# A change to a kernel

A Trainium2 kernel in raw Bass. Each change is traced through the code before it is run; then its result is given, and at the end why.

## The inputs

From the reference program:

~~~python
kernel_name = 'mk_adaln_d1_jaxref_r4_d2d41f'
~~~

The reference program's inputs, by name, type and shape:

~~~text
L0_attn_X: float32 [4, 512, 512]
L0_attn_W_in: float32 [512, 1536]
L0_attn_b_in: float32 [1536]
L0_attn_W_out: float32 [512, 512]
L0_attn_b_out: float32 [512]
L0_attn_gamma: float32 [512]
L0_attn_beta: float32 [512]
L0_ffn_W_up: float32 [512, 512]
L0_ffn_W_down: float32 [512, 512]
L0_ffn_W_gate: float32 [8, 512]
L0_ffn_W_expert: float32 [512, 512]
L0_c: float32 [4, 512]
L0_wmod: float32 [512, 3072]
~~~

## The kernel

This version passes the check below. Parts that the changes do not touch are left out, as marked.

~~~python
import concourse.bass as bass
from concourse import mybir
from contextlib import ExitStack
P = 128
B, S, D = 4, 512, 512
NT = S // P
NC = D // P
ROT = D // 4
NE = 8
NCOMP = 6
EPS = 1e-5
MIN_GATE = 0.25
IDENTITY_WEIGHT = 0.5
COL_GAMMA, COL_BETA, COL_BQ, COL_C, COL_WG = 0, NC, 2 * NC, 3 * NC, 3 * NC + NC * B
COLS = COL_WG + NC * NE
# ... lines 16 to 23 stand in the diff
T_BANKS = (6, 7)
SUM_BANK = 6
SMALL_BANK = 7
def build(nc, X, cols, ident, rot, w, wmod, brow, out):
# ... lines 28 to 38 left out
    with ctx:
        def sb(name, shape, dt=f32):
            return ctx.enter_context(nc.sbuf_tensor(name, shape, dt))
        def sem(name):
            return ctx.enter_context(nc.semaphore(name))
# ... lines 44 to 49 left out
        g_hi = sb("g_hi", [P, NC, S], f32r)
        g_lo = sb("g_lo", [P, NC, S], f32r)
        xs = sb("xs", [P, B * NT * D])
        hb = sb("hb", [P, 2, NT, D])
# ... lines 54 to 56 left out
        gate_bc = sb("gate_bc", [P, B * D])
# ... lines 58 to 60 left out
        v_sb = sb("v_sb", [P, 2, D])
# ... lines 62 to 110 left out
        ps = ctx.enter_context(nc.psum_tensor("ps", [P, 8, 512], f32))
        col_in = sem("col_in")
        const_in = sem("const_in")
# ... lines 114 to 119 left out
        row_out = sem("row_out")
        ca_in = sem("ca_in")
        ga_in = sem("ga_in")
# ... lines 123 to 134 left out
        wlo_out = sem("wlo_out")
# ... lines 136 to 138 left out
        gate_out = sem("gate_out")
# ... lines 140 to 142 left out
        afold = sem("afold")
# ... lines 144 to 150 left out
        z_s = sem("z_s")
        t_ps, t_full, t_his, t_los = (sem(n) for n in ("t_ps", "t_full", "t_his", "t_los"))
        base_s = sem("base_s")
        xsum_s = sem("xsum_s")
        xmn_s = sem("xmn_s")
        kv_ps, kb_s, kv_sb = sem("kv_ps"), sem("kb_s"), sem("kv_sb")
        nsq_s, rnm_s, wgt_s = sem("nsq_s"), sem("rnm_s"), sem("wgt_s")
# ... lines 158 to 166 stand in the diff
        e_ps, es_s = sem("e_ps"), sem("es_s")
        d_ps, d_y, out_s = sem("d_ps"), sem("d_y"), sem("out_s")
# ... lines 169 to 172 left out
        def wait(eng, s, v):
            if v > 0:
                eng.wait_ge(s, v)
        def tok(b, t):
            return slice((b * NT + t) * D, (b * NT + t + 1) * D)
        def x_slot(b):
# ... lines 179 to 193 stand in the diff
        W_ORDER = (WK, WV, WQ, WO, WUP, WEXP, WDOWN)
        w_raw = (stage[:, 0, :], stage[:, 1, :], x_slot(2), stage[:, 0, :], stage[:, 1, :], stage[:, 0, :], stage[:, 1, :])
        @block.sync
        def _(sp):
# ... lines 198 to 204 left out
            sp.dma_start(gate_bc[:], wmod[4]).then_inc(wm_in[4], 16)
# ... lines 206 to 216 left out
            sp.dma_start(mod_rows[ROW_CA], rows[:, 0, :]).then_inc(row_out, 16)
            sp.dma_start(mod_rows[ROW_SA], rows[:, 1, :]).then_inc(row_out, 16)
            sp.wait_ge(mod_sb, 5)
            sp.dma_start(mod_rows[ROW_GA], gate_rows[:, 0, :]).then_inc(gate_out, 16)
            sp.dma_start(mod_rows[ROW_GB], gate_rows[:, 1, :]).then_inc(gate_out, 16)
            sp.dma_start(bkv_bc[:].rearrange("p a d -> p (a d)"), brow[0:1, 0:2 * D].to_broadcast([P, 2 * D])).then_inc(const_in, 16)
            sp.dma_start(rot_sb[:], rot).then_inc(const_in, 16)
            sp.dma_start(bo_bc[:], brow[0:1, 2 * D:3 * D].to_broadcast([P, D])).then_inc(const_in, 16)
# ... lines 225 to 227 left out
            def load_modulation(b):
                sp.wait_ge(h1_s, b * NT)
# ... lines 230 to 237 stand in the diff
            sp.wait_ge(row_out, 32)
            load_modulation(1)
            sp.wait_ge(gate_out, 32)
            for b in range(B):
                sp.dma_start(gate_bc[:, b * D:(b + 1) * D],
                             mod_rows[ROW_GA, b:b + 1, :].to_broadcast([P, D])).then_inc(ga_in, 16)
# ... lines 244 to 251 left out
            sp.wait_ge(wlo_out, NC)
# ... lines 253 to 268 left out
        def _(pool):
            def power(dst, src, n, s):
                nc.gpsimd.tensor_tensor(dst, src, expo[:, 0:n], ALU.pow).then_inc(s, 1)
            def rstd_x(g):
                pool.wait_ge(xve_s, g + 1)
                power(xrs[:], xve[:], NT, xrs_s)
            def rstd_h(g, t0, n):
                pool.wait_ge(hve_s, g * NT + t0 + n)
                wait(pool, z_s, g * NT)
                nc.gpsimd.tensor_tensor(hrs[:, t0:t0 + n], hve[:, t0:t0 + n], expo[:, 0:n], ALU.pow).then_inc(hrs_s, n)
# ... lines 279 to 283 left out
            def weight(b, t):
                n = b * NT + t
                pool.wait_ge(nsq_s, n * 2 + 2)
                wait(pool, wgt_s, n - 1)
                power(rnm[:, t % 2, :], nsq[:, t % 2, :], 2, rnm_s)
                pool.wait_ge(rnm_s, n + 1)
# ... lines 290 to 353 stand in the diff
            rstd_x(0)
            rstd_h(0, 0, 2)
# ... lines 356 to 366 stand in the diff
        @block.scalar
        def _(act):
            def split_hi(i):
                act.wait_ge(w_in[i], 16)
                if i in (4, 5):
                    act.wait_ge(kv_ps, B * NT)
                if i == 6:
                    act.wait_ge(q_ps, B * NC)
                nc.scalar.activation(w_hi[:, W_ORDER[i]].rearrange("p k n -> p (k n)"), w_raw[i], ACT.Copy).then_inc(whi, 1)
# ... lines 376 to 382 stand in the diff
                    nc.scalar.activation(sqj[:], src, ACT.Square,
                                         accum_out=nsq[:, t % 2, i:i + 1]).then_inc(nsq_s, 1)
# ... lines 385 to 387 left out
            def x_sums(g):
                act.wait_ge(x_in, g * 16 + 16)
                for t in range(NT):
                    wait(act, xsum_s, (g - 2) * 2 * NT + t)
                    nc.scalar.activation(xjunk[:], xs[:, tok(g, t)], ACT.Identity,
                                         accum_out=xsum[:, t:t + 1]).then_inc(xsum_s, 1)
            def x_squares(g):
                act.wait_ge(xmn_s, g - 1)
                for t in range(NT):
                    act.wait_ge(xsum_s, (g - 2) * 2 * NT + NT + t)
                    nc.scalar.activation(xjunk[:], xs[:, tok(g, t)], ACT.Square, bias=xmn[:, t:t + 1],
                                         accum_out=xss[:, t:t + 1]).then_inc(xsum_s, 1)
            def normalise_x(g):
                wait(act, t_ps, g * NC)
                act.wait_ge(xnm_s, g + 1)
                for t in range(NT):
                    nc.scalar.activation(z[:, t, :], xs[:, tok(g, t)], ACT.Identity, bias=xnm[:, t:t + 1],
                                         scale=xrs[:, t:t + 1]).then_inc(xn_s, 1)
            def normalise(g, t0, n):
                act.wait_ge(hnm_s, g * NT + t0 + n)
                if t0 == 0:
                    wait(act, t_ps, g * NC)
                for t in range(t0, t0 + n):
                    src = h_row_of(g, t) if g < B else xs[:, tok(g - B, t)]
                    nc.scalar.activation(z[:, t, :], src, ACT.Identity, bias=hnm[:, t:t + 1],
                                         scale=hrs[:, t:t + 1]).then_inc(z_s, 1)
            def t_evac(g, c):
# ... lines 415 to 425 left out
            def q_evac(b, c):
                n = b * NC + c
                act.wait_ge(q_ps, n + 1)
                if c == 0:
                    act.wait_ge(ab_sb, b + 1)
                whole = ps[:, Q_BANKS[c], :]
                nc.scalar.activation(whole, whole, ACT.Identity,
                                     bias=ab_col[:, c:c + 1], scale=a_col[:, c:c + 1]).then_inc(q_full, 1)
                act.wait_ge(q_full, n + 1)
                nc.scalar.activation(g_hi[:, c, :], whole, ACT.Copy).then_inc(q_his, 1)
            def u_evac(b, c):
                act.wait_ge(u_ps, b * NC + c + 1)
                nc.scalar.activation(g_hi[:, c, :], ps[:, U_BANKS[c % 2], :], ACT.Relu).then_inc(u_his, 1)
            def e_evac(b, t):
# ... lines 440 to 444 left out
                else:
# ... lines 446 to 481 stand in the diff
            nc.scalar.activation(sc_t[:, 0, :], col[:, COL_C:COL_C + NC * B], ACT.Exp, scale=-1.0).then_inc(c_exp, 1)
            nc.scalar.activation(wg_r[:, :, 0:NE], col[:, COL_WG:COLS].rearrange("p (k e) -> p k e", k=NC),
                                 ACT.Copy).then_inc(wg_hi_s, 1)
            normalise_x(0)
            normalise(0, 0, 2)
            normalise(0, 2, 2)
            act.wait_ge(mod_ps, 5)
            nc.scalar.activation(gate_abs, ps[0:B, 4:6, :], ACT.Abs, scale=2.0).then_inc(g2_s, 1)
            for c in range(NC):
                split_hi_k(c)
# ... lines 492 to 498 stand in the diff
                act.wait_ge(lg_ps, b + 1)
                nc.scalar.activation(lgt, ps[0:2 * NE, SMALL_BANK, :], ACT.Copy).then_inc(lg_t, 1)
# ... lines 501 to 505 left out
                if not last:
                    normalise(b + B + 1, 0, NT)
                for c in range(NC):
                    if not last:
                        t_evac(b + B + 1, c)
                    if c % 2 or last:
                        e_evac(b, c // 2 if not last else c)
# ... lines 513 to 521 stand in the diff
        @block.vector
        def _(dve):
            v = nc.vector
            def split_lo(i):
                dve.wait_ge(whi, 4)
                r = W_ORDER[i]
                v.tensor_tensor(w_lo[:, r].rearrange("p k n -> p (k n)"), w_raw[i],
                                w_hi[:, r].rearrange("p k n -> p (k n)").bitcast(f32), ALU.subtract).then_inc(wlo, 1)
            def split_lo_out(k):
                dve.wait_ge(whi, 2)
                v.tensor_tensor(w_lo[:, WO, k, :], w_raw[3][:, k * D:(k + 1) * D],
                                w_hi[:, WO, k, :].bitcast(f32), ALU.subtract).then_inc(wlo_out, 1)
            def x_stats(g):
                dve.wait_ge(x_in, g * 16 + 16)
                for t in range(NT):
                    v.bn_stats(xst[:, t, :], xs[:, tok(g, t)]).then_inc(xst_s, 1)
            def x_aggr(g):
                for t in range(NT):
                    dve.wait_ge(xst_s, g * NT + t + 1)
                    v.bn_aggr(xmv[:, t, :], xst[:, t, :]).then_inc(xmv_s, 1)
                dve.wait_ge(xmv_s, g * NT + NT)
                v.tensor_scalar(xve[:], xmv[:, :, 1], EPS, None, ALU.add).then_inc(xve_s, 1)
            def x_mean(g):
                dve.wait_ge(xsum_s, (g - 2) * 2 * NT + NT)
                v.tensor_scalar(xmn[:], xsum[:], -1.0 / D, None, ALU.mult).then_inc(xmn_s, 1)
            def x_var(g):
                dve.wait_ge(xsum_s, (g - 1) * 2 * NT)
                v.tensor_scalar(xve[:], xss[:], 1.0 / D, EPS, ALU.mult, ALU.add).then_inc(xve_s, 1)
            def x_shift(g):
                dve.wait_ge(xrs_s, g + 1)
                wait(dve, xn_s, g * NT)
                if g < 2:
                    v.scalar_tensor_tensor(xnm[:], xmv[:, :, 0], -1.0, xrs[:], ALU.mult, ALU.mult).then_inc(xnm_s, 1)
                else:
                    dve.wait_ge(xmn_s, g - 1)
                    v.tensor_tensor(xnm[:], xmn[:], xrs[:], ALU.mult).then_inc(xnm_s, 1)
            def h_row(g, t):
                n = g * NT + t
                h = h_row_of(g, t)
                if g == 0:
                    dve.wait_ge(scaled0_s, t + 1)
                    v.tensor_tensor(h, h, ps[:, 3, :], ALU.add).then_inc(h1_s, 1)
                else:
# ... lines 565 to 567 left out
                    v.tensor_tensor(h, h, sa_bc[:], ALU.add).then_inc(h1_s, 1)
            def h_stats(g, t):
                dve.wait_ge(h1_s, g * NT + t + 1)
# ... lines 571 to 578 stand in the diff
                    dve.wait_ge(hst_s, g * NT + t + 1)
                    v.bn_aggr(hmv[:, t, :], hst[:, t, :]).then_inc(hmv_s, 1)
                dve.wait_ge(hmv_s, g * NT + t0 + n)
                v.tensor_scalar(hve[:, t0:t0 + n], hmv[:, t0:t0 + n, 1], EPS, None, ALU.add).then_inc(hve_s, n)
            def h_shift(g, t0, n):
                dve.wait_ge(hrs_s, g * NT + t0 + n)
                v.scalar_tensor_tensor(hnm[:, t0:t0 + n], hmv[:, t0:t0 + n, 0], -1.0, hrs[:, t0:t0 + n],
                                       ALU.mult, ALU.mult).then_inc(hnm_s, n)
            def t_split(g, c):
                dve.wait_ge(t_his, g * NC + c + 1)
                v.tensor_tensor(t_lo[:, g % 2, c, :], ps[:, T_BANKS[c % 2], :], t_hi[:, g % 2, c, :].bitcast(f32),
# ... lines 590 to 603 stand in the diff
                v.tensor_tensor(cross[:, ROT:2 * ROT], k[:, ROT:2 * ROT], val[:, 0:ROT], ALU.mult).then_inc(kcross, 1)
                wait(dve, kacc, n)
                v.tensor_tensor(prod[:, 0:D], k, val, ALU.mult).then_inc(kprod, 1)
                dve.wait_ge(kcross, n * 2 + 2)
                v.tensor_tensor(prod[:, D + ROT:D + 2 * ROT], cross[:, 0:ROT], cross[:, ROT:2 * ROT],
                                ALU.add).then_inc(krot, 1)
                dve.wait_ge(kprod, n + 1)
                v.tensor_tensor(prod[:, D:D + ROT], prod[:, 0:ROT], prod[:, ROT:2 * ROT], ALU.subtract).then_inc(krot, 1)
                dve.wait_ge(krot, n * 3 + 2)
                v.tensor_tensor(prod[:, D:D + 2 * ROT], prod[:, D:D + 2 * ROT], rot_sb[:, t, :],
                                ALU.mult).then_inc(krot, 1)
            def kv_sum(b, t):
# ... lines 616 to 618 left out
                if t == 0:
                    wait(dve, a_ps, b)
                    v.tensor_scalar(acc[:], prod[:], wgt[:, 0:1], None, ALU.mult).then_inc(kacc, 1)
                else:
                    dve.wait_ge(kacc, n)
                    v.scalar_tensor_tensor(acc[:], prod[:], wgt[:, t % 2:t % 2 + 1], acc[:],
                                           ALU.mult, ALU.add).then_inc(kacc, 1)
            def a_pairs(b):
                dve.wait_ge(kacc, b * NT + NT)
                blocks = acc[:].rearrange("p (g i r) -> p g i r", g=3, i=2)
                v.tensor_tensor(fold, blocks[:, 0:3:2, 0, :], blocks[:, 0:3:2, 1, :], ALU.add).then_inc(afold, 1)
                dve.wait_ge(afold, b * 3 + 1)
                v.tensor_tensor(pair[:, 0, :], fold[:, 0, :], fold[:, 1, :], ALU.add).then_inc(afold, 1)
                v.tensor_tensor(pair[:, 1, :], fold[:, 0, :], fold[:, 1, :], ALU.subtract).then_inc(afold, 1)
            def a_evac(b):
                dve.wait_ge(a_ps, b + 1)
                v.tensor_scalar(a_col[:], ps[:, SUM_BANK, 0:NC], 1.0 - IDENTITY_WEIGHT, IDENTITY_WEIGHT,
                                ALU.mult, ALU.add).then_inc(a_sb, 1)
                dve.wait_ge(a_sb, b + 1)
                v.tensor_tensor(ab_col[:], a_col[:], col[:, COL_BQ:COL_BQ + NC], ALU.mult).then_inc(ab_sb, 1)
            def q_split(b, c):
# ... lines 640 to 733 stand in the diff
            v.memset(expo[:], -0.5).then_inc(cst, 1)
            dve.wait_ge(c_exp, 1)
            v.tensor_scalar(sc_t[:, 1, :], sc_t[:, 0, :], 1.0, None, ALU.add).then_inc(c_steps, 1)
# ... lines 737 to 739 left out
            v.tensor_tensor(sc[:], sc_t[:, 2, :], col[:, COL_C:COL_C + NC * B], ALU.mult).then_inc(c_steps, 1)
# ... lines 741 to 743 left out
            x_stats(0)
            x_aggr(0)
            dve.wait_ge(mod_ps, 1)
            v.tensor_scalar(rows[:, 0, :], ps[0:B, 0, :], 1.0, None, ALU.add).then_inc(mod_sb, 1)
            x_shift(0)
            dve.wait_ge(mod_ps, 2)
            v.tensor_copy(rows[:, 1, :], ps[0:B, 1, :]).then_inc(mod_sb, 1)
            def scale_row0(t):
                dve.wait_ge(bc_ps, 1)
                dve.wait_ge(xn_s, t + 1)
                v.tensor_tensor(h_row_of(0, t), z[:, t, :], ps[:, 2, :], ALU.mult).then_inc(scaled0_s, 1)
# ... lines 755 to 771 left out
            v.tensor_scalar(cb_col[:].rearrange("p (b c) -> p c b", c=NC),
                            ps[:, 0, 0:NC * B].rearrange("p (c b) -> p c b", c=NC), 1.0, None, ALU.add).then_inc(mod_sb, 1)
            h_shift(0, 2, 2)
# ... lines 775 to 782 left out
            v.tensor_scalar(sign, ps[0:B, 4:6, :], 0.0, 0.5, ALU.is_ge, ALU.subtract).then_inc(mod_sb, 1)
            dve.wait_ge(mod_sb, 4)
            v.scalar_tensor_tensor(gate_rows, gate_abs, 2 * MIN_GATE, sign, ALU.max, ALU.mult).then_inc(mod_sb, 1)
            t_split(0, 0)
            split_v(1)
            dve.wait_ge(mod_ps, 6)
            v.tensor_copy(sb_col[:].rearrange("p (b c) -> p c b", c=NC),
                          ps[:, 1, 0:NC * B].rearrange("p (c b) -> p c b", c=NC)).then_inc(mod_sb, 1)
            t_split(0, 1)
# ... lines 792 to 801 stand in the diff
                dve.wait_ge(lg_s, b * 2 + 1)
                v.tensor_tensor(lg[:], lg2[:, :, 0:NE], lg2[:, :, NE:2 * NE], ALU.add).then_inc(lg_s, 1)
# ... lines 804 to 809 left out
            def routing_sum(b):
                dve.wait_ge(ex_s, b + 1)
                v.tensor_tensor(tsum[:], tex[:, :, 0], tex[:, :, 1], ALU.add).then_inc(lg_sum, 1)
# ... lines 813 to 815 left out
                v.tensor_tensor(trw[:], tex[:], trec[:].rearrange("p (t o) -> p t o", o=1).to_broadcast([P, NT, 2]),
                                ALU.mult).then_inc(lg_sum, 1)
                dve.wait_ge(lg_sum, b * 3 + 3)
                v.tensor_tensor(rsum[:], trw[:, :, 0], trw[:, :, 1], ALU.add).then_inc(rsum_s, 1)
            def u_split(b, c):
                dve.wait_ge(u_his, b * NC + c + 1)
                v.scalar_tensor_tensor(g_lo[:, c, :], ps[:, U_BANKS[c % 2], :], 0.0, g_hi[:, c, :].bitcast(f32),
# ... lines 823 to 847 left out
            def ffn(b):
                last = b == B - 1
                for c in range(NC):
# ... lines 851 to 853 left out
                    if 0 < b < B - 1:
                        x2_rows(b + B + 1, c)
                    if c == 1:
                        routing_sum(b)
                if 0 < b < B - 1:
                    h_aggr(b + B + 1, 0, NT)
                    h_shift(b + B + 1, 0, NT)
                dve.wait_ge(gb_in[b], 16)
                for c in range(NC):
                    if not last:
                        t_split(b + B + 1, c)
# ... lines 865 to 870 left out
                    d_evac(b, 3)
# ... lines 872 to 886 stand in the diff
        def _(pe):
            mm = nc.tensor.matmul
            def three(dst, l_hi, l_lo, r_hi, r_lo, start, stop):
                mm(dst, l_hi, r_hi, start=start, stop=False)
                mm(dst, l_hi, r_lo, start=False, stop=False)
                return mm(dst, l_lo, r_hi, start=False, stop=stop)
            def mod_row(bank, src, sems):
                for k in range(NC):
                    pe.wait_ge(sems[k % len(sems)], 16)
                    last = mm(ps[0:B, bank, :], sc[:, k * B:(k + 1) * B], src[:, k * D:(k + 1) * D],
                              start=(k == 0), stop=(k == NC - 1))
                last.then_inc(mod_ps, 1)
            def mod_col(bank, src, s):
                pe.wait_ge(s, 16)
                for c in range(NC):
                    for k in range(NC):
                        last = mm(ps[:, bank, c * B:(c + 1) * B], src[:, k * D + c * P:k * D + (c + 1) * P],
                                  sc[:, k * B:(k + 1) * B], start=(k == 0), stop=(k == NC - 1))
                last.then_inc(mod_ps, 1)
# ... lines 906 to 923 stand in the diff
                    lo, hi = t_lo[:, b % 2, k, t * P:(t + 1) * P], t_hi[:, b % 2, k, t * P:(t + 1) * P]
                    for bank, r, split in zip(banks, (WK, WV), (wlo_k, wlo_v)):
                        if t == 0:
                            pe.wait_ge(split, k + 1)
                        last = three(ps[:, bank, :], hi, lo, w_hi[:, r, k, :], w_lo[:, r, k, :], k == 0, k == NC - 1)
                last.then_inc(kv_ps, 1)
            def feature_chunk(g, bank, r, c, s):
                for k in range(NC):
                    last = three(ps[:, bank, :], w_hi[:, r, k, c * P:(c + 1) * P], w_lo[:, r, k, c * P:(c + 1) * P],
                                 t_hi[:, g % 2, k, :], t_lo[:, g % 2, k, :], k == 0, k == NC - 1)
# ... lines 934 to 940 stand in the diff
                mm(a[:, 2:3], acc[:, 2 * P:3 * P], half[:, 0:1], start=True, stop=True)
                mm(a[:, 3:4], acc[:, 3 * P:4 * P], half[:, 0:1], start=True, stop=True).then_inc(a_ps, 1)
            def out_rows_of(b):
                for t in range(NT):
                    for k in range(NC):
# ... lines 946 to 968 stand in the diff
                        transposes(b + 1, 1)
# ... lines 970 to 976 stand in the diff
            for i in range(2):
                pe.wait_ge(mod_sb, i + 1)
                mm(ps[:, 2 + i, :], ones, rows[0:1, i, :], start=True, stop=True).then_inc(bc_ps, 1)
            mod_row(4, x_slot(1), wm_in[2:3])
            mod_col(0, gate_bc[:], wm_in[4])
# ... lines 982 to 991 left out
            def expert_rows(b, t):
                for k in range(NC):
                    if b == 0 and t == 0:
                        pe.wait_ge(wlo_expert, k + 1)
                    done = three(ps[:, E_BANKS[t], :], t_hi[:, b % 2, k, t * P:(t + 1) * P], t_lo[:, b % 2, k, t * P:(t + 1) * P],
                                 w_hi[:, WEXP, k, :], w_lo[:, WEXP, k, :], k == 0, k == NC - 1)
                done.then_inc(e_ps, 1)
            def ffn(b):
                last = b == B - 1
                pe.wait_ge(t_los, (b + B) * NC + NC)
                for k in range(NC):
                    mm(ps[0:2 * NE, SMALL_BANK, :], wg_r[:, k, :], t_hi[:, b % 2, k, :], start=(k == 0), stop=False)
# ... lines 1004 to 1009 stand in the diff
                pe.wait_ge(wlo, 1)
                for c in range(NC):
                    if c < 2:
                        if b == 0:
                            pe.wait_ge(o_y, (B - 1) * NT + c + 1)
                        wait(pe, d_y, (b * NT + c - 2) * 2 + 1)
# ... lines 1016 to 1018 left out
                    if c == 0:
                        pe.wait_ge(lg_t, b + 1)
                        for t in range(NT):
                            done = nc.tensor.transpose(ps[:, SMALL_BANK, t * 2 * NE:(t + 1) * 2 * NE],
                                                       lgt[:, t * P:(t + 1) * P], idn[0:2 * NE, 0:2 * NE])
                        done.then_inc(lg_ps2, 1)
                if b == 0:
                    pe.wait_ge(o_y, B * NT)
# ... lines 1027 to 1033 left out
                for i, (t, part, bank) in enumerate(LAST_PARTS if last else whole):
# ... lines 1035 to 1041 left out
                    for k in range(NC):
                        done = three(ps[:, bank, part], g_hi[:, k, t * P:(t + 1) * P], g_lo[:, k, t * P:(t + 1) * P],
# ... lines 1044 to 1089 left out
~~~

## The check

Each version is built for the chip and then run in the instruction-level simulator with its race detector on. The run must end, and the outputs must be finite and agree with the reference within bounds. A version can fail by a data race, a semaphore race, a deadlock, NaN or inf, wrong values, a read of memory that it has not written, or a refusal by the build. The simulator fills memory that was never written with NaN and refuses most reads of bytes that still belong to an earlier tile.

## Change 1, to the kernel above

~~~diff
--- before.py
+++ after.py
@@ -16,8 +16,8 @@
 WK, WV, WQ, WO = range(4)
 WUP, WEXP, WDOWN = WK, WV, WQ
 X_PAIR, Y_PAIR = (0, 1), (2, 3)
-Q_BANKS = (4, 5, 2, 3)
-O_BANKS = (4, 5, 2, 3)
+Q_BANKS = (2, 3, 4, 5)
+O_BANKS = ((4, 5, 0, 1), (4, 5, 0, 1), (4, 5, 0, 1), (4, 5, 2, 3))
 U_BANKS = (4, 5)
 E_BANKS = (0, 1, 2, 3)
 D_BANKS = (4, 5)
@@ -158,9 +158,7 @@
         kprod, kcross, krot, kacc = (sem(n) for n in ("kprod", "kcross", "krot", "kacc"))
         a_ps, a_sb, ab_sb = sem("a_ps"), sem("a_sb"), sem("ab_sb")
         q_ps, q_full, q_his, q_los = (sem(n) for n in ("q_ps", "q_full", "q_his", "q_los"))
-        o_ps, o_y = sem("o_ps"), sem("o_y")
-        og_dve, x2_dve = sem("og_dve"), sem("x2_dve")
-        og_pool, x2_pool = sem("og_pool"), sem("x2_pool")
+        o_ps, o_y, x2_s = sem("o_ps"), sem("o_y"), sem("x2_s")
         lg_ps, lg_s, top_s, ex_s, rsum_s = (sem(n) for n in ("lg_ps", "lg_s", "top_s", "ex_s", "rsum_s"))
         lg_sum = sem("lg_sum")
         u_ps, u_his, u_los = (sem(n) for n in ("u_ps", "u_his", "u_los"))
@@ -179,15 +177,8 @@
             return xs[:, b * NT * D:(b + 1) * NT * D]
         def h_row_of(g, t):
             return hb[:, g % 2, t, :]
-        def kv_pair(b, t):
-            return Y_PAIR if t == 2 or (b == 0 and t == 0) else X_PAIR
-        def before_on_pair(b, t):
-            n = b * NT + t
-            while n > 0:
-                n -= 1
-                if kv_pair(n // NT, n % NT) == kv_pair(b, t):
-                    return n
-            return None
+        def kv_pair(t):
+            return Y_PAIR if t % 2 else X_PAIR
         N_CONST = 3 * 16
         HALF = D // 2
         LAST_PARTS = [(0, slice(0, D), 4), (1, slice(0, D), 5), (2, slice(0, D), 6), (3, slice(0, HALF), 7), (3, slice(HALF, D), 4)]
@@ -230,8 +221,7 @@
                 sp.dma_start(ca_bc[:], mod_rows[ROW_CA, b:b + 1, :].to_broadcast([P, D])).then_inc(ca_in, 16)
                 sp.dma_start(sa_bc[:], mod_rows[ROW_SA, b:b + 1, :].to_broadcast([P, D])).then_inc(ca_in, 16)
             def load_gate_b(b):
-                sp.wait_ge(x2_dve, b * 2 + 2)
-                sp.wait_ge(x2_pool, b * 2 + 2)
+                sp.wait_ge(x2_s, b * NT + NT)
                 sp.dma_start(gate_bc[:, b * D:(b + 1) * D],
                              mod_rows[ROW_GB, b:b + 1, :].to_broadcast([P, D])).then_inc(gb_in[b], 16)
             load_x(1)
@@ -290,64 +280,70 @@
                 wait(pool, kacc, n - 1)
                 nc.gpsimd.tensor_tensor(wgt[:, t % 2:t % 2 + 1], rnm[:, t % 2, 0:1], rnm[:, t % 2, 1:2],
                                         ALU.mult).then_inc(wgt_s, 1)
-            def x2_out(b, t):
-                pool.wait_ge(o_y, b * NT + t + 1)
-                h = h_row_of(b, t)
-                nc.gpsimd.tensor_tensor(h, h, gate_bc[:, b * D:(b + 1) * D], ALU.mult).then_inc(og_pool, 1)
-                pool.wait_ge(og_pool, b * 2 + t - 1)
-                nc.gpsimd.tensor_tensor(xs[:, tok(b, t)], xs[:, tok(b, t)], h, ALU.add).then_inc(x2_pool, 1)
-            def base(g, t):
-                pool.wait_ge(z_s, g * NT + t + 1)
-                h = h_row_of(g, t)
+            def residual(g, t):
+                n = g * NT + t
+                h, x = h_row_of(g, t), xs[:, tok(g, t)]
+                pool.wait_ge(z_s, n + 1)
                 nc.gpsimd.tensor_tensor(h, h, bo_bc[:], ALU.add).then_inc(base_s, 1)
+                pool.wait_ge(base_s, n * 3 + 1)
+                nc.gpsimd.tensor_tensor(h, h, gate_bc[:, g * D:(g + 1) * D], ALU.mult).then_inc(base_s, 1)
+                pool.wait_ge(base_s, n * 3 + 2)
+                nc.gpsimd.tensor_tensor(x, x, h, ALU.add).then_inc(base_s, 1)
             def scale_rows(g, t):
                 pool.wait_ge(xn_s, g * NT + t + 1)
-                if g >= 2:
-                    pool.wait_ge(x2_dve if t < 2 else x2_pool, (g - 2) * 2 + t % 2 + 1)
+                if g >= 3:
+                    pool.wait_ge(x2_s, (g - 3) * NT + t + 1)
+                elif g == 2:
+                    pool.wait_ge(base_s, (t + 1) * 3)
                 if t == 0:
                     pool.wait_ge(ca_in, g * 32)
                 nc.gpsimd.tensor_tensor(h_row_of(g, t), z[:, t, :], ca_bc[:], ALU.mult).then_inc(scaled_s, 1)
+            def attention_first():
+                rstd_x(1)
+                weight(0, 0)
+                for t in range(3):
+                    scale_rows(1, t)
+                weight(0, 1)
+                scale_rows(1, 3)
+                rstd_h(1, 0, 2)
+                weight(0, 2)
+                rstd_h(1, 2, 2)
+                pool.wait_ge(const_in, N_CONST)
+                pool.wait_ge(ga_in, B * 16)
+                residual(0, 0)
+                weight(0, 3)
+                rstd_x(2)
+                for t in range(1, NT):
+                    residual(0, t)
             def attention(b):
-                if b == 0:
-                    rstd_x(1)
+                more = b < B - 1
+                if more:
+                    for t in range(NT):
+                        scale_rows(b + 1, t)
                 weight(b, 0)
-                if b == 0:
-                    pool.wait_ge(gate_out, 32)
-                    scale_rows(1, 0)
-                    scale_rows(1, 1)
-                    scale_rows(1, 2)
-                    weight(b, 1)
-                    scale_rows(1, 3)
-                    rstd_h(1, 0, NT)
-                    weight(b, 2)
-                    weight(b, 3)
-                    rstd_x(2)
+                if b == 1:
+                    residual(1, 0)
+                weight(b, 1)
+                if more:
+                    rstd_h(b + 1, 0, NT)
                 else:
-                    if b < B - 1:
-                        scale_rows(b + 1, 0)
-                        scale_rows(b + 1, 1)
-                    if b == 1:
-                        pool.wait_ge(ga_in, B * 16)
-                    x2_out(b - 1, 2)
-                    x2_out(b - 1, 3)
-                    if b < B - 1:
-                        scale_rows(b + 1, 2)
-                        scale_rows(b + 1, 3)
-                    weight(b, 1)
-                    if b + 2 < B:
-                        rstd_x(b + 2)
-                    rstd_h(b + 1, 0, NT)
-                    weight(b, 2)
-                    weight(b, 3)
-                pool.wait_ge(afold, b * 3 + 3)
-                if b == 0:
-                    pool.wait_ge(const_in, N_CONST)
-                    pool.wait_ge(wlo_out, NC)
-                    for t in range(NT):
-                        base(0, t)
-                if b < B - 1:
-                    for t in range(NT):
-                        base(b + 1, t)
+                    rstd_h(B, 0, NT)
+                if b + 2 < B:
+                    rstd_x(b + 2)
+                if b == 1:
+                    residual(1, 1)
+                weight(b, 2)
+                if b == 1:
+                    residual(1, 2)
+                elif more:
+                    residual(b + 1, 0)
+                weight(b, 3)
+                if b == 1:
+                    residual(1, 3)
+                    residual(2, 0)
+                if more:
+                    for t in range(1, NT):
+                        residual(b + 1, t)
                 else:
                     low_part(5, whi, (3,) * NC, wlo_expert)
             pool.wait_ge(cst, 4)
@@ -356,11 +352,10 @@
             rstd_h(0, 2, 2)
             low_part(0, whi_k, (1, 2, 3, 4), wlo_k)
             low_part(2, whi, (1,) * NC, wlo_q)
-            for b in range(B):
+            attention_first()
+            for b in range(1, B):
                 attention(b)
             rstd_h(B + 1, 0, NT)
-            x2_out(B - 1, 2)
-            x2_out(B - 1, 3)
             low_part(6, whi, (5,) * NC, wlo_down)
             for g in range(B + 2, 2 * B):
                 rstd_h(g, 0, NT)
@@ -376,7 +371,7 @@
             def norm_sums(b, t):
                 n = b * NT + t
                 wait(act, rnm_s, n - 1)
-                k_rows, v_rows = ps[:, kv_pair(b, t)[0], :], v_sb[:, t % 2, :]
+                k_rows, v_rows = ps[:, kv_pair(t)[0], :], v_sb[:, t % 2, :]
                 for i, (src, ready) in enumerate(((k_rows, kb_s), (v_rows, kv_sb))):
                     act.wait_ge(ready, n + 1)
                     wait(act, nsq_s, n * 2 + i)
@@ -446,36 +441,43 @@
                     wait(act, d_y, (b * NT + t - 2) * 2 + 1)
                 nc.scalar.activation(es[:, t % 2, :], ps[:, E_BANKS[t], :], ACT.Copy,
                                      scale=rsum[:, t:t + 1]).then_inc(es_s, 1)
+            def attention_first():
+                norm_sums(0, 0)
+                normalise_x(1)
+                norm_sums(0, 1)
+                split_hi(3)
+                x_sums(2)
+                x_squares(2)
+                norm_sums(0, 2)
+                normalise(1, 0, 2)
+                normalise(1, 2, 2)
+                norm_sums(0, 3)
+                for c in range(NC):
+                    t_evac(1, c)
+                normalise_x(2)
+                for c in range(NC):
+                    q_evac(0, c)
             def attention(b):
-                if b > 0:
-                    for c in range(NC):
-                        q_evac(b - 1, c)
                 norm_sums(b, 0)
-                if b == 0:
-                    normalise_x(1)
-                elif b + 2 < B:
+                if b + 2 < B:
                     x_sums(b + 2)
+                norm_sums(b, 1)
+                if b + 2 < B:
                     x_squares(b + 2)
-                norm_sums(b, 1)
-                if b == 0:
-                    split_hi(3)
-                    x_sums(2)
-                    x_squares(2)
-                elif b < B - 1:
-                    normalise(b + 1, 0, 2)
+                normalise(b + 1, 0, NT)
                 norm_sums(b, 2)
-                if b == 0:
-                    normalise(1, 0, 2)
-                    normalise(1, 2, 2)
-                elif b < B - 1:
-                    normalise(b + 1, 2, 2)
-                else:
-                    normalise(B, 0, NT)
                 norm_sums(b, 3)
                 if b == B - 1:
                     split_hi(5)
-                for c in range(NC):
-                    t_evac(b + 1, c)
+                    split_hi(4)
+                q_evac(b, 0)
+                q_evac(b, 1)
+                t_evac(b + 1, 0)
+                t_evac(b + 1, 1)
+                q_evac(b, 2)
+                t_evac(b + 1, 2)
+                t_evac(b + 1, 3)
+                q_evac(b, 3)
                 if b + 2 < B:
                     normalise_x(b + 2)
             act.wait_ge(col_in, 16)
@@ -492,7 +494,8 @@
                 t_evac(0, c)
             split_hi(2)
             act.wait_ge(mod_sb, 6)
-            for b in range(B):
+            attention_first()
+            for b in range(1, B):
                 attention(b)
             def ffn(b):
                 last = b == B - 1
@@ -513,9 +516,6 @@
                 if not last:
                     e_evac(b, 2)
                     e_evac(b, 3)
-            split_hi(4)
-            for c in range(NC):
-                q_evac(B - 1, c)
             split_hi(6)
             for b in range(B):
                 ffn(b)
@@ -571,8 +571,7 @@
                 v.bn_stats(hst[:, t, :], h_row_of(g, t)).then_inc(hst_s, 1)
             def x2_rows(g, t):
                 if t == 0:
-                    dve.wait_ge(x2_dve, (g - B + 1) * 2)
-                    dve.wait_ge(x2_pool, (g - B + 1) * 2)
+                    dve.wait_ge(x2_s, (g - B + 1) * NT)
                 v.bn_stats(hst[:, t, :], xs[:, tok(g - B, t)]).then_inc(hst_s, 1)
             def h_aggr(g, t0, n):
                 for t in range(t0, t0 + n):
@@ -590,14 +589,14 @@
                                 ALU.subtract).then_inc(t_los, 1)
             def kv_rows(b, t):
                 n = b * NT + t
-                k_bank, v_bank = kv_pair(b, t)
+                k_bank, v_bank = kv_pair(t)
                 dve.wait_ge(kv_ps, n + 1)
                 v.tensor_tensor(ps[:, k_bank, :], ps[:, k_bank, :], bkv_bc[:, 0, :], ALU.add).then_inc(kb_s, 1)
                 wait(dve, nsq_s, (n - 1) * 2)
                 v.tensor_tensor(v_sb[:, t % 2, :], ps[:, v_bank, :], bkv_bc[:, 1, :], ALU.add).then_inc(kv_sb, 1)
             def kv_products(b, t):
                 n = b * NT + t
-                k, val = ps[:, kv_pair(b, t)[0], :], v_sb[:, t % 2, :]
+                k, val = ps[:, kv_pair(t)[0], :], v_sb[:, t % 2, :]
                 dve.wait_ge(kv_sb, n + 1)
                 dve.wait_ge(nsq_s, n * 2 + 1)
                 v.tensor_tensor(cross[:, 0:ROT], k[:, 0:ROT], val[:, ROT:2 * ROT], ALU.mult).then_inc(kcross, 1)
@@ -640,94 +639,117 @@
                 dve.wait_ge(q_his, b * NC + c + 1)
                 v.tensor_tensor(g_lo[:, c, :], ps[:, Q_BANKS[c], :], g_hi[:, c, :].bitcast(f32),
                                 ALU.subtract).then_inc(q_los, 1)
-            def o_evac(b, t):
+            def x2_out(b, t):
                 n = b * NT + t
+                y = hb[:, (b + 1) % 2, t, :]
                 dve.wait_ge(o_ps, n + 1)
-                dve.wait_ge(base_s, n + 1)
-                h = h_row_of(b, t)
-                v.tensor_tensor(h, ps[:, O_BANKS[t], :], h, ALU.add).then_inc(o_y, 1)
-            def x2_out(b, t):
-                dve.wait_ge(o_y, b * NT + t + 1)
-                h = h_row_of(b, t)
-                v.tensor_tensor(h, h, gate_bc[:, b * D:(b + 1) * D], ALU.mult).then_inc(og_dve, 1)
-                dve.wait_ge(og_dve, b * 2 + t + 1)
-                v.tensor_tensor(xs[:, tok(b, t)], xs[:, tok(b, t)], h, ALU.add).then_inc(x2_dve, 1)
-            def finish_rows(b):
-                o_evac(b, 0)
-                o_evac(b, 1)
-                x2_out(b, 0)
-                o_evac(b, 2)
-                x2_out(b, 1)
-                o_evac(b, 3)
+                dve.wait_ge(base_s, ((b + 1) * NT + t + 1) * 3 if b < B - 1 else B * NT * 3)
+                v.tensor_tensor(y, ps[:, O_BANKS[b][t], :], gate_bc[:, b * D:(b + 1) * D], ALU.mult).then_inc(o_y, 1)
+                dve.wait_ge(o_y, n + 1)
+                v.tensor_tensor(xs[:, tok(b, t)], xs[:, tok(b, t)], y, ALU.add).then_inc(x2_s, 1)
+            def q_splits_from(b, c0):
+                for c in range(c0, NC):
+                    q_split(b, c)
+            def attention_first():
+                x_stats(1)
+                x_aggr(1)
+                dve.wait_ge(const_in, N_CONST)
+                dve.wait_ge(row_out, 32)
+                kv_rows(0, 0)
+                x_shift(1)
+                kv_products(0, 0)
+                kv_sum(0, 0)
+                kv_rows(0, 1)
+                kv_products(0, 1)
+                h_row(1, 0)
+                h_row(1, 1)
+                h_stats(1, 0)
+                h_stats(1, 1)
+                h_aggr(1, 0, 2)
+                x_mean(2)
+                kv_sum(0, 1)
+                kv_rows(0, 2)
+                h_shift(1, 0, 2)
+                h_row(1, 2)
+                h_row(1, 3)
+                h_stats(1, 2)
+                h_stats(1, 3)
+                h_aggr(1, 2, 2)
+                kv_products(0, 2)
+                h_shift(1, 2, 2)
+                kv_sum(0, 2)
+                kv_rows(0, 3)
+                kv_products(0, 3)
+                t_split(1, 0)
+                t_split(1, 1)
+                kv_sum(0, 3)
+                a_pairs(0)
+                x_var(2)
+                t_split(1, 2)
+                t_split(1, 3)
+                x_shift(2)
+                for k in range(NC):
+                    split_lo_out(k)
+                a_evac(0)
             def attention(b):
-                if b > 0:
-                    a_evac(b - 1)
+                more = b < B - 1
+                if b == 1:
                     for c in range(NC):
-                        q_split(b - 1, c)
-                if b == 0:
-                    x_stats(1)
-                    x_aggr(1)
-                    dve.wait_ge(const_in, N_CONST)
-                    dve.wait_ge(row_out, 32)
-                kv_rows(b, 0)
-                if b == 0:
-                    x_shift(1)
-                kv_products(b, 0)
-                if b > 0:
-                    finish_rows(b - 1)
-                    if b + 2 < B:
-                        x_mean(b + 2)
-                kv_sum(b, 0)
-                if 0 < b < B - 1:
+                        q_split(0, c)
+                if more:
                     h_row(b + 1, 0)
                     h_row(b + 1, 1)
-                elif b == B - 1:
-                    for t in range(NT):
-                        x2_rows(B, t)
-                    h_aggr(B, 0, NT)
-                kv_rows(b, 1)
-                if b > 0 and b + 2 < B:
-                    x_var(b + 2)
-                kv_products(b, 1)
-                if 0 < b < B - 1:
+                kv_rows(b, 0)
+                kv_products(b, 0)
+                if more:
+                    h_row(b + 1, 2)
+                    h_row(b + 1, 3)
+                kv_sum(b, 0)
+                if more:
                     h_stats(b + 1, 0)
                     h_stats(b + 1, 1)
-                    h_row(b + 1, 2)
-                    h_row(b + 1, 3)
+                else:
+                    x2_rows(B, 0)
+                    x2_rows(B, 1)
+                kv_rows(b, 1)
+                if b + 2 < B:
+                    x_mean(b + 2)
+                kv_products(b, 1)
+                if more:
                     h_stats(b + 1, 2)
                     h_stats(b + 1, 3)
-                    h_aggr(b + 1, 0, NT)
-                elif b == 0:
-                    for t in range(NT):
-                        h_row(1, t)
-                    for t in range(NT):
-                        h_stats(1, t)
-                    h_aggr(1, 0, NT)
-                    x_mean(2)
                 else:
-                    h_shift(B, 0, NT)
+                    x2_rows(B, 2)
+                    x2_rows(B, 3)
+                h_aggr(b + 1, 0, NT)
                 kv_sum(b, 1)
-                if b < B - 1:
-                    h_shift(b + 1, 0, NT)
+                h_shift(b + 1, 0, NT)
                 kv_rows(b, 2)
                 kv_products(b, 2)
-                if b + 2 < B and b > 0:
-                    x_shift(b + 2)
                 kv_sum(b, 2)
+                if b + 2 < B:
+                    x_var(b + 2)
                 kv_rows(b, 3)
                 kv_products(b, 3)
+                x2_out(b - 1, 0)
+                kv_sum(b, 3)
+                a_pairs(b)
+                x2_out(b - 1, 1)
+                if b + 2 < B:
+                    x_shift(b + 2)
+                x2_out(b - 1, 2)
+                a_evac(b)
+                x2_out(b - 1, 3)
+                if not more:
+                    split_lo(4)
+                q_split(b, 0)
+                q_split(b, 1)
                 t_split(b + 1, 0)
                 t_split(b + 1, 1)
-                kv_sum(b, 3)
-                a_pairs(b)
-                if b == 0:
-                    x_var(2)
+                q_split(b, 2)
                 t_split(b + 1, 2)
                 t_split(b + 1, 3)
-                if b == 0:
-                    x_shift(2)
-                    for k in range(NC):
-                        split_lo_out(k)
+                q_split(b, 3)
             v.memset(half[:, 0:1], 1.0).then_inc(cst, 1)
             v.memset(half[:, 1:2], 0.5).then_inc(cst, 1)
             v.memset(ones, 1.0).then_inc(cst, 1)
@@ -792,10 +814,9 @@
             for c in range(2, NC):
                 split_v(c)
                 t_split(0, c)
-            for b in range(B):
+            attention_first()
+            for b in range(1, B):
                 attention(b)
-                if b == 0:
-                    dve.wait_ge(ga_in, B * 16)
             def routing(b):
                 dve.wait_ge(lg_ps2, b + 1)
                 v.tensor_copy(lg2[:], ps[:, SMALL_BANK, 0:NT * 2 * NE].rearrange("p (t e) -> p t e", t=NT)).then_inc(lg_s, 1)
@@ -872,15 +893,12 @@
                 else:
                     for i in range(len(LAST_PARTS)):
                         d_evac_last(i)
-            a_evac(B - 1)
-            for c in range(NC):
-                q_split(B - 1, c)
-            split_lo(4)
             for t in range(NT):
                 x2_rows(B + 1, t)
             h_aggr(B + 1, 0, NT)
-            finish_rows(B - 1)
             h_shift(B + 1, 0, NT)
+            for t in range(NT):
+                x2_out(B - 1, t)
             for b in range(B):
                 ffn(b)
         @block.tensor
@@ -906,18 +924,25 @@
             def transposes(g, c):
                 if c == 0:
                     pe.wait_ge(z_s, g * NT + NT)
+                    if 1 < g <= B:
+                        pe.wait_ge(a_sb, g)
                 wait(pe, t_los, g * NC + c - 1)
                 for t in range(NT):
                     last = nc.tensor.transpose(ps[:, T_BANKS[c % 2], t * P:(t + 1) * P], z[:, t, c * P:(c + 1) * P], idn[:])
                 last.then_inc(t_ps, 1)
             def kv_tile(b, t):
-                prior = before_on_pair(b, t)
-                if prior is not None:
-                    pe.wait_ge(kv_sb, prior + 1)
-                    pe.wait_ge(kprod, prior + 1)
-                if b > 0 and t == 2:
-                    pe.wait_ge(o_y, (b - 1) * NT + NT)
-                banks = kv_pair(b, t)
+                n = b * NT + t
+                if t >= 2:
+                    pe.wait_ge(kv_sb, n - 1)
+                    pe.wait_ge(kprod, n - 1)
+                elif t == 1:
+                    wait(pe, q_los, (b - 1) * NC + 2)
+                elif b == 1:
+                    pe.wait_ge(kv_sb, 3)
+                    pe.wait_ge(kprod, 3)
+                else:
+                    wait(pe, o_y, (b - 1) * NT)
+                banks = kv_pair(t)
                 for k in range(NC):
                     if t == 0:
                         pe.wait_ge(t_los, b * NC + k + 1)
@@ -934,7 +959,7 @@
                 last.then_inc(s, 1)
             def a_sums(b):
                 pe.wait_ge(afold, b * 3 + 3)
-                pe.wait_ge(t_los, (b + 1) * NC + 3)
+                pe.wait_ge(t_los, (b if b else 1) * NC + 3)
                 a = ps[:, SUM_BANK, :]
                 mm(a[:, 0:1], pair[:, 0, :], half[:, 1:2], start=True, stop=True)
                 mm(a[:, 1:2], pair[:, 1, :], half[:, 1:2], start=True, stop=True)
@@ -946,23 +971,26 @@
                         if t == 0:
                             pe.wait_ge(q_los, b * NC + k + 1)
                             pe.wait_ge(wlo_out, k + 1)
-                        done = three(ps[:, O_BANKS[t], :], g_hi[:, k, t * P:(t + 1) * P], g_lo[:, k, t * P:(t + 1) * P],
+                        if t == 2 and k == 0 and b < B - 1:
+                            pe.wait_ge(kv_sb, (b + 1) * NT + 3)
+                            pe.wait_ge(kprod, (b + 1) * NT + 3)
+                        done = three(ps[:, O_BANKS[b][t], :], g_hi[:, k, t * P:(t + 1) * P], g_lo[:, k, t * P:(t + 1) * P],
                                      w_hi[:, WO, k, :], w_lo[:, WO, k, :], k == 0, k == NC - 1)
                     done.then_inc(o_ps, 1)
             def attention(b):
-                kv_tile(b, 0)
+                for t in range(NT):
+                    kv_tile(b, t)
                 if b > 0:
                     out_rows_of(b - 1)
-                for t in range(1, NT):
-                    kv_tile(b, t)
+                    a_sums(b)
                 for c in range(NC):
                     if b == 0 and c == 0:
                         pe.wait_ge(wlo_q, NC)
                     if c < 2:
-                        wait(pe, o_y, (b - 1) * NT + c + 1)
+                        pe.wait_ge(kv_sb, b * NT + 4)
+                        pe.wait_ge(kprod, b * NT + 4)
                     else:
-                        pe.wait_ge(kv_sb, b * NT + 3)
-                        pe.wait_ge(kprod, b * NT + 3)
+                        wait(pe, o_y, (b - 1) * NT + c - 1)
                     feature_chunk(b, Q_BANKS[c], WQ, c, q_ps)
                     if c == 1:
                         transposes(b + 1, 0)
@@ -970,7 +998,8 @@
                     if c == 2:
                         transposes(b + 1, 2)
                         transposes(b + 1, 3)
-                a_sums(b)
+                if b == 0:
+                    a_sums(0)
             pe.wait_ge(c_steps, 3)
             mod_row(0, x_slot(2), ca_w)
             mod_row(1, x_slot(3), sa_w)
@@ -1004,6 +1033,7 @@
                     done = mm(ps[0:NE, SMALL_BANK, :], wg_r[:, k, 0:NE], t_lo[:, b % 2, k, :], start=False, stop=(k == NC - 1))
                 done.then_inc(lg_ps, 1)
                 if b == 0:
+                    pe.wait_ge(o_y, (B - 1) * NT)
                     expert_rows(0, 0)
                     expert_rows(0, 1)
                     out_rows_of(B - 1)
~~~

### Trace

1. The hunks in order.
- Constants: Q_BANKS becomes (2,3,4,5). O_BANKS becomes per-batch, (4,5,0,1) for b<3 and (4,5,2,3) for b=3.
- Semaphores: og_*/x2_dve/x2_pool go; x2_s comes.
- kv_pair(t): even t on banks 0,1, odd t on 2,3.
- load_gate_b waits x2_s.
- Pool: base and x2_out become residual (three ops on base_s); scale_rows gets new waits; attention_first is split off.
- Act: attention_first, and q_evac(b) moves inside attention(b).
- DVE: x2_out reads O banks, multiplies by the gate into hb, adds to xs; attention is reordered.
- PE: transposes, kv_tile, a_sums, out_rows_of, attention and ffn waits change.

2. Algebra of the residual. Before: x + gate·(o + h + bo). Now residual gives x += (h+bo)·gate, and x2_out adds o·gate. Equal. The `y` scratch is hb[(b+1)%2, t], the slot of h for g=b+1. It is written after base_s ≥ ((b+1)*NT+t+1)*3, when residual(b+1,t) has finished with it; b=3 waits 48. Residual order on Pool must be n=0..15: first 0..3; b=1: residual(1,0..3), (2,0), (2,1..3); b=2: (3,0), (3,1..3). So base_s counts match n*3+1.

3. Is h(1) normalised before its residual, and does h_stats finish? residual waits z_s n+1, and z follows hnm, which follows all stats of that part. h is read by bn_stats and by normalise; both closed by z_s.

4. scale_rows(g,t) writes hb[g%2,t]. Previous users for g ≥ 2: residual(g-2,t), and y of x2_out(g-3,t), since (g-3+1)%2 = g%2. g=2: base_s ≥ (t+1)*3, covering residual(0,t). g=3: x2_s ≥ t+1, and x2_out(0,t) itself waited base_s for residual(1,t). So x2_s orders both. The add's read of y is the op that increments x2_s. z is read under xn_s g*NT+t+1.

5. Is z overwritten early? normalise_x(g) waits t_ps g*NC; normalise(g) with t0=0 waits t_ps g*NC, and needs h_stats, which follow h_row, hence scale_rows of all its rows. normalise(1,0,2) writes z[0:2] after hnm of rows 0,1, whose scale_rows read z. Closed. Pool's x reads of xs against normalise_x: residual(g,t) writes xs(g,t) after z_s. normalise_x(g) and x_squares(g) read xs(g,t) earlier in Act order, ahead of normalise(g); Act is in order and z_s completes after. bn_stats of xs(0), xs(1) precede x_shift. Closed through completion.

6. DVE x2_out's add into xs(b,t) against residual(b,t): base_s covers (b+1)'s rows, so higher. gate_bc for b is read by residual and x2_out; load_gate_b waits x2_s b*4+4. ga_in is waited only on Pool in attention_first, ahead of residual(0,0). In x2_out DVE reads gate_bc only after base_s ≥15, so the order is transitive.

7. PSUM, kv_tile. b=0: t=0 on banks 0,1 waits `wait(pe, o_y, -4)`, nothing. Last earlier users of banks 0,1: mod_col(0) and mod_col(1), read by cb_col and sb_col copies on DVE (mod_sb up to 6). Does t=0 use bank 1 with k=0 before sb_col's read?

8. In the old code the b=0, t=0 tile was on Y_PAIR (2,3), t=1 on X_PAIR, perhaps for that reason. New: tile (0,0) on X_PAIR. DVE order: `t_split(0, 0)`, `split_v(1)`, wait mod_ps 6, copy ps[:,1,0:16] into sb_col, mod_sb 6, `t_split(0, 1)`. PE: k=0 waits t_los 1, wlo_k 1 for bank 0, then wlo_v 1 for bank 1. split_v(1) precedes the sb_col copy; split_v(0) presumably is earlier still, in an omitted line, giving wlo_v ≥1. So the k=0 bank-1 matmul, start=True, could run before the copy of bank 1 by DVE, if nothing on PE between waits mod_sb 6. PE lines 982 to 991 are left out; they hold mod_col(1) and perhaps the remaining waits, and the call of transposes(0,..) and attention.

9. PE's own earlier waits matter: transposes(0,c) waits t_los c-1: for c=3, `wait(pe, t_los, 2)`. If transposes(0, 0..3) all precede attention(0), PE passes t_los ≥2 before kv_tile(0,0), and t_split(0,1) comes after the sb_col copy on DVE. DVE completes its instructions in order, so t_los 2 implies the copy is done. The transposes must precede: kv_tile(0,0) with k up to 3 needs t_los 4, which needs t_ps 4, and attention(0) transposes only b+1=1. So all four transposes(0,c) are issued before attention(0), and the c=3 one waits t_los 2. Banks 0 and 1 are closed by `wait(pe, t_los, g * NC + c - 1)`.

10. Tile (0,1), banks 2,3, waits q_los -2: none. Earlier users: scale_row0 and h_row(0,t) read banks 2,3. z_s for batch 0 rows needs those, and transposes(0,0) waits z_s 4. Closed.

11. Tile (0,2): n=2, kv_sb ≥1, kprod ≥1. Bank 0's readers of tile 0: kv_rows in place, Act Square (norm_sums), cross and prod. kprod 1 comes after cross in DVE order; the Act square is waited by nsq_s n*2+1 before the products. Closed. Tile (0,3): kv_sb 2, kprod 2. Closed.

12. Q banks at b=0: c=0 bank 2, c=1 bank 3 wait kv_sb 4, kprod 4, closing tile 3. c=2,3 on 4,5: wait o_y -3: none. Banks 4,5 earlier held mod_row gate rows, read by Act Abs and DVE is_ge (mod_sb 4), before t_split(0,0). Closed. T banks 6,7: transposes(1,0), 1<g false; previous SUM use none.

13. a_sums(0): after all q chunks and transposes(1,3), waits t_los 7: bank 6 of transposes(1,2) read by t_split(1,2). Closed. Bank 6 only. PE waits for t_los 7 while t_evac(1,c) on Act is before q_evac(0). Order in DVE: t_split(1,0), (1,1), kv_sum(0,3), a_pairs, t_split(1,2): fine.

14. Tile (1,0), banks 0,1: waits kv_sb 3, kprod 3 (tile (0,2)). Closed. Tile (1,1), banks 2,3: q_los ≥ 2; q_split(0,0),(0,1) read those banks after Act. DVE attention(1) begins with q_split(0,0..3), ahead of kv_rows(1,0). q_evac(0) precedes norm_sums(1,0) on Act, waiting ab_sb 1 from a_evac(0). Closed. Tile (1,2): kv_sb 5. Then out_rows_of(0): banks 4,5 for t=0,1, with q_los 4 in the k loop, covering Q 4,5 readers. t=2,3 on 0,1: kv_sb 7, kprod 7 → tile (1,2) done. Closed.

15. Liveness at b=1: PE issues kv tiles, out_rows(0), a_sums(1) (afold 6; t_los 7), then q. a_sums(1) writes bank 6; its former reader a_evac(0): a_ps order, PE writes bank 6 only after transposes(1,2)... a_sums(0) wrote columns 0–3, read by a_evac(0), before kv_rows(1,0) on DVE; kv_sb 7 covers it. DVE: kv_products(1,3), `x2_out(0,0)` waits o_ps 1 and base_s 15 = residual(1,0). PE reaches out_rows(0) after kv tiles; its t=2 wait kv_sb 7, kprod 7 has come before. kv_sum(1,3) needs wgt(1,3).

16. Pool at b=1: scale_rows(2,0..3), weight(1,0), residual(1,0), weight(1,1), rstd_h(2), rstd_x(3), residual(1,1), weight(1,2), residual(1,2), weight(1,3), residual(1,3), residual(2,0..3). scale_rows(2) waits xn_s 12: normalise_x(2) is in Act attention_first, needing t_ps 8 = transposes(1,3) and x_shift(2). Those come before. ca_in 64 for load_modulation(2) on SP waits h1_s 8. Given. rstd_h(2) needs hve from h_aggr(2), after h_stats, kv_products(1,1); normal. wgt(1,1) precedes rstd_h. rstd_x(3) waits xve_s 4: x_var(3) on DVE after kv_sum(1,2), which waits wgt(1,2), whose weight(1,2) is on Pool after rstd_x(3)!

17. Test that. DVE attention(1): `kv_sum(b, 2)` and then `if b + 2 < B: x_var(b + 2)`. Pool attention(1): `if b + 2 < B: rstd_x(b + 2)` before `weight(b, 2)`. rstd_x(3): `pool.wait_ge(xve_s, g + 1)` = 4. xve_s increments: x_aggr(0), x_aggr(1), x_var(2), x_var(3): one each, so 4 needs x_var(3). kv_sum's waits are lines 616 to 618, left out. They hold the wait on wgt_s, because kv_sum reads wgt[:, t%2] written by Pool.

18. What would kv_sum wait? It must have wgt_s ≥ n+1 = 7 for (1,2), else a race on wgt. wgt_s 7 is the increment of weight(1,2). So DVE waits for Pool's weight(1,2), Pool waits at rstd_x(3) for xve_s 4, and x_var(3) is behind kv_sum(1,2) in DVE order. A cycle. Compare the former code: DVE had x_var(b+2) between kv_rows(b,1) and kv_products(b,1), before kv_sum(b,1), and Pool rstd_x after weight(b,1): consistent. At b=0, new: Pool weight(0,3) then rstd_x(2); DVE x_var(2) after kv_sum(0,3): consistent.

19. Could kv_sum(1,2) be satisfied by an earlier value? Pool's `weight` itself does `wait(pool, kacc, n - 1)`, so wgt slots alternate by n; only the exact count distinguishes. With a wait below 7, slot 0 would be read unordered with weight(1,2)'s write. The omitted three lines must hold this wait in a version that passes.

20. Remaining places, briefly. Act x_squares(3) follows norm_sums(1,1) and needs xmn_s 2 from x_mean(3), after kv_rows(1,1): fine. transposes(2,0) waits a_sb 2, and a_evac(1) follows x2_out(0,2); PE has issued out_rows by then. transposes(2,0), a_evac(1) and x2_out(0,2) come after the stall.

21. Forecast. The copy, bank and hb hazards close on printed waits. The fault met first is at b=1: Pool stands at rstd_x(3), DVE at kv_sum(1,2), each needing the other, on every schedule. The kernel is expected to hang; the one unseen support is the wgt_s wait in lines 616 to 618.

Verdict before the run: it deadlocks (chance of passing: 4 in 100).

### Result

The version deadlocked.

~~~text
DeadlockException: Deadlock detected!
simulate(): machine quiescent with 9 timeline(s) still parked — deadlock:
  Core 0: DVE waits for PL, PL waits for DVE.
  Core 0: DVE is stuck at I-1368 (EventSemaphore, just before kernel.py:623): wgt_s (Sem189) is 6 and must be >= 7. PL I-299 (TensorTensor, kernel.py:281) would add 1, but comes 7 instructions after I-287, where PL is stuck; 9 more instructions would add to it.
  Core 0: PL is stuck at I-287 (TensorTensor, kernel.py:261): xve_s (Sem164) is 3 and must be >= 4. DVE I-1371 (TensorScalarPtr, kernel.py:549) would add 1, but comes 2 instructions after I-1368, where DVE is stuck.
  Core 0: ACT is stuck at I-646 (EventSemaphore, just before kernel.py:378): kb_s (Sem185) is 7 and must be >= 8. DVE I-1373 (TensorTensor, kernel.py:594) would add 1, but comes 3 instructions after I-1368, where DVE is stuck; 8 more instructions would add to it.
  Core 0: SP is stuck at I-118 (DMACopy, kernel.py:225): x2_s (Sem203) is 0 and must be >= 4. DVE I-1392 (TensorTensor, kernel.py:649) would add 1, but comes 14 instructions after I-1368, where DVE is stuck; 15 more instructions would add to it.
  Core 0: PE is stuck at I-2526 (EventSemaphore, just before kernel.py:964): afold (Sem161) is 3 and must be >= 6. DVE I-1398 (TensorTensor, kernel.py:628) would add 1, but comes 17 instructions after I-1368, where DVE is stuck; 8 more instruc
~~~

## Trying a fix

Steps 16 to 18 found this fault. At b=1 the vector engine stands in `kv_sum(1, 2)` with `wgt_s` at 6, needing 7; Pool stands in `rstd_x(3)` with `xve_s` at 3, needing 4. `x_var(b + 2)` must precede `kv_sum(b, 2)`.

~~~diff
--- before.py
+++ after.py
@@ -727,7 +727,7 @@
                 kv_rows(b, 2)
                 kv_products(b, 2)
-                kv_sum(b, 2)
                 if b + 2 < B:
                     x_var(b + 2)
+                kv_sum(b, 2)
                 kv_rows(b, 3)
                 kv_products(b, 3)
~~~

`x_var(3)` now needs only `x_squares(3)`, which precedes the `norm_sums(1, 2)` that `kv_products(1, 2)` waited for, so Pool gets `xve_s` 4 and reaches `weight(1, 2)`. Reuse of `xve` stays ordered by `x_shift(2)`, which waited for `xrs_s`. No count moves. The risk is a second fault in batches 2 and 3, which never ran; the printed waits there close, but the order of some left-out loads is unseen. Chance of passing: 86 in 100.

The patched version passed the check.

The run confirms that the build, the race detector and the value comparison accept the patched version, batches 2 and 3 included; it was not run on a chip. The patch cures the fault. It gives up only one piece of the new DVE order: `kv_sum(1, 2)` now stands behind the wait of `x_var(3)`. Moving Pool's `rstd_x(b + 2)` behind `weight(b, 2)` would break the cycle too, by the code. So the "must" before the patch was too strict: moving `x_var(b + 2)` is one way out, not the only one.

## Why change 1 failed

A wait holds everything behind it in its engine's stream; the code and the message give this rule. Before the change, at b = 1, `x_var(b + 2)` stood between `kv_rows(b, 1)` and `kv_products(b, 1)`, ahead of `kv_sum(b, 2)`, which protected Pool's order. A chip would hang too, since by the Trainium skill (Debugging Trainium Hangs) an unsatisfiable set of semaphore waits is a usual cause. This was not run there.

The trace in hindsight. The forecast was right, by the right cause. Steps 16 to 18 decided it. Step 18 inferred the `wgt_s` wait from left-out lines, and the message confirms it.

Step 14 is false in its reason for bank 4. In `out_rows_of(0)` the matmul for t = 0, k = 0 overwrites bank 4 after waiting `q_los` for 1 only, so "q_los 4 in the k loop" does not cover it. What closes it is the earlier wait of `kv_tile(1, 2)` on `kv_sb` 5, because `kv_rows(1, 0)` stands behind all four `q_split(0, c)` on DVE. Step 12 gives `o_y` -3 for c = 2 and 3; for c = 3 it is -2, which is no wait either. Neither slip touches the verdict.

Step 8 guessed at the left-out place of `split_v(0)`; step 9 did not need it. No doubt about the PSUM banks is settled by the deadlock itself; the pass of the patched version shows only that the simulator accepted them.

To carry over. When a change reorders the work of two engines that feed each other, list the semaphore handoffs in each direction and check that no increment that an engine waits for stands, in the other stream, behind a wait that only a later instruction of the first engine can satisfy. Check this in the first and in a middle trip; such a cycle can also run through more than two engines.
